# Two transformer layers with cross-attention and mixture-of-experts feed-forward

A Trainium2 kernel in raw Bass, and a series of changes to it. Each change is traced through the code, then its result is given.

`build` works in stages: a setup block loads constants, and each layer then runs attention, slot assignment (`slots`), its inversion into `token_of_slot` (`invert`) and the experts. The engines of a stage run software-pipelined loops in parallel and are ordered by semaphore counts; the waits that close an engine's part of a block stand before every engine's work in the next block. Most buffers are carved afresh for each stage from one SBUF tensor, `arena`, of 15904 float32 words per partition, while the expert weights lie in `W`. In `experts0`, Pool gathers rows of `ts`, TensorE transposes and multiplies them, ScalarE and VectorE form the gated hidden rows, and `sp` stores results to `ys`. The expert biases are split into three BF16 parts, written to `bias_parts` in DRAM, and read back as `b12`, which a matmul against ones adds to each product.

## The inputs

The reference program's inputs, by name, type and shape:

~~~text
x: float32 [128, 64, 128]
ctx_1024: float32 [128, 64, 128]
mask_BxS2_bf0: bool [128, 64]
L0_xattn_Wq: float32 [128, 128]
L0_xattn_bq: float32 [128]
L0_xattn_Wk: float32 [128, 128]
L0_xattn_bk: float32 [128]
L0_xattn_Wv: float32 [128, 128]
L0_xattn_bv: float32 [128]
L0_xattn_Wo: float32 [128, 128]
L0_xattn_bo: float32 [128]
L0_ffn_norm_scale: float32 [128]
L0_ffn_gate_w: float32 [32, 128]
L0_ffn_gate_b: float32 [32]
L0_ffn_w1: float32 [32, 256, 128]
L0_ffn_b1: float32 [32, 256]
L0_ffn_w2: float32 [32, 128, 128]
L0_ffn_b2: float32 [32, 128]
L1_xattn_Wq: float32 [128, 128]
L1_xattn_bq: float32 [128]
L1_xattn_Wk: float32 [128, 128]
L1_xattn_bk: float32 [128]
L1_xattn_Wv: float32 [128, 128]
L1_xattn_bv: float32 [128]
L1_xattn_Wo: float32 [128, 128]
L1_xattn_bo: float32 [128]
L1_ffn_gate_w: float32 [8, 128]
L1_ffn_w1: float32 [8, 352, 128]
L1_ffn_w3: float32 [8, 352, 128]
L1_ffn_w2: float32 [8, 128, 352]
~~~

## The kernel

This version passes the check below. Parts that the changes do not touch are left out, as marked.

~~~python
from contextlib import ExitStack
from functools import partial
import concourse.bass as bass
from concourse import mybir
F32 = mybir.dt.float32
BF16 = mybir.dt.bfloat16
F16 = mybir.dt.float16
I32 = mybir.dt.int32
U32 = mybir.dt.uint32
U8 = mybir.dt.uint8
ALU = mybir.AluOpType
ACT = mybir.ActivationFunctionType
AX = mybir.AxisListType
P = 128
B, S, D = 128, 64, 128
HEADS = 16
HD = D // HEADS
TOKENS = B * S
TILES = TOKENS // P
ITERS = TILES // 2
UNITS = 4
SCALE = float(HD) ** -0.5
EPS = 1e-5
MASKED = -1e30
E0, K0, F0 = 32, 4, 128
E1, K1, F1 = 8, 2, 352
F1_BLOCKS = [128, 128, 96]
GROUP = 4
SLOT_TILES = [TOKENS * K0 // P + E0, TOKENS * K1 // P + 2 * E1]
HALF_SLOT_TILES = SLOT_TILES[1] // 2
SUM_FROM = HALF_SLOT_TILES // GROUP + 2
RING = 4
STORE_LAG = 6
LIMIT = 7.0
ARENA = 15904
# ... lines 36 to 49 left out
def build(nc, a, out, ts, ys, bias_parts):
    with ExitStack() as ctx:
        def sb(name, shape, dt=F32):
            return ctx.enter_context(nc.sbuf_tensor(name, shape, dt))
        def sem(name):
            return ctx.enter_context(nc.semaphore(name))
        bank = [ctx.enter_context(nc.psum_tensor(f"bank{i}", [P, 512], F32)) for i in range(8)]
        X = sb("X", [P, TILES, D])
        token_of_slot = sb("token_of_slot", [P, SLOT_TILES[0]], I32)
        W = sb("W", [P, E0 * 3 * F0])
# ... lines 60 to 70 left out
        cos = sb("cos", [P, S])
        sin = sb("sin", [P, S])
        ones_f = sb("ones_f", [P, 1])
        power = sb("power", [P, 2])
        Wm = sb("Wm", [P, 10, D])
        bias_t = sb("bias_t", [P, 8])
        bias_r = sb("bias_r", [P, 3, D])
        gate_w = sb("gate_w", [P, E0 + E1])
        gate_b = sb("gate_b", [P, E0])
        Vbd = [sb(f"Vbd{q}", [P, 8, 4, 2, HD + 1]) for q in range(2)]
        arena = sb("arena", [P, ARENA])
        place = [0]
        def carve(width, dt=F32):
            lo = place[0]
            place[0] += width if dt in (F32, I32, U32) else (width + 1) // 2
            assert place[0] <= ARENA, place[0]
            v = arena[:, lo:place[0]]
            return v if dt == F32 else v.bitcast(dt)
        def carve2(width, dt=F32):
            return [carve(width, dt) for _ in range(2)]
        W0a = W[:, 0:E0 * 256].rearrange("p (e f) -> p e f", e=E0)
        W0b = W[:, E0 * 256:E0 * 384].rearrange("p (e f) -> p e f", e=E0)
        W1a = W[:, 0:E1 * 704].rearrange("p (e f) -> p e f", e=E1)
        W1b = W[:, E1 * 704:E1 * 1088].rearrange("p (e f) -> p e f", e=E1)
        expert_in = sem("expert_in")
        const_in = sem("const_in")
        setup_dve = sem("setup_dve")
        setup_pool = sem("setup_pool")
        N_CONST = 22
        wide_t = carve(P)
        mask_u8 = arena[0:2, 256:256 + TILES * S // 4].bitcast(U8)
        with nc.Block() as block:
            @block.sync
            def _(sp):
                row = lambda x: x.rearrange("(a n) -> a n", a=1).broadcast_to([P, D])
                col = lambda x: x.rearrange("(n a) -> n a", a=1)
                loads = [(ident[:], a["ident"]), (head_of[:], a["head_of"]), (wide_t, a["before"]),
                         (cos[:], a["cos"]), (sin[:], a["sin"]), (gate_w[:, 0:E0], a["gate0"]),
                         (gate_w[:, E0:E0 + E1], a["gate1"]),
                         (Wm[:].rearrange("p w d -> p (w d)").rearrange("p (w d) -> p w d", w=10), a["proj"]),
                         (gate_b[:], a["L0_ffn_gate_b"].rearrange("(a n) -> a n", a=1).broadcast_to([P, E0])),
                         (mask_u8.rearrange("b (i s) -> b i s", i=TILES),
                          a["mask"].rearrange("(i b) s -> b i s", b=2)),
                         (arena[0:2, 4096:4096 + P], a["seq_of"])]
                for n, name in enumerate(("L0_xattn_bq", "L0_xattn_bk", "L1_xattn_bq", "L1_xattn_bk", "bqr", "bkr",
                                          "L0_xattn_bv", "L1_xattn_bv")):
                    loads.append((bias_t[:, n:n + 1], col(a[name])))
                for n, name in enumerate(("L0_xattn_bo", "L0_ffn_norm_scale", "L1_xattn_bo")):
                    loads.append((bias_r[:, n, :], row(a[name])))
                assert len(loads) == N_CONST
                for dst, src in loads:
                    sp.dma_start(dst, src).then_inc(const_in, 16)
                sp.dma_start(W0a, a["w1_0"]).then_inc(expert_in, 16)
                sp.dma_start(W0b, a["w2_0"]).then_inc(expert_in, 16)
            @block.vector
            def _(dve):
                nc.vector.memset(ones_b[:], 1.0)
                nc.vector.memset(ones_f[:], 1.0)
                nc.vector.memset(power[:], -0.5)
                dve.wait_ge(const_in, 16 * N_CONST)
                nc.vector.tensor_copy(before[:], wide_t)
                nc.vector.tensor_copy(seq_of[:], arena[0:2, 4096:4096 + P])
                nc.vector.tensor_scalar(mask_rows[:].rearrange("b i s -> b (i s)"), mask_u8, MASKED, None,
                                        ALU.mult).then_inc(setup_dve, 1)
                dve.wait_ge(setup_dve, 1)
            @block.gpsimd
            def _(pool):
                for q in range(2):
                    nc.gpsimd.memset(Vbd[q][:], 0.0).then_inc(setup_pool, 1)
                pool.wait_ge(setup_pool, 2)
                for q in range(2):
                    nc.gpsimd.memset(Vbd[q][0:64, :, :, 0, HD:HD + 1], 1.0)
                    nc.gpsimd.memset(Vbd[q][64:128, :, :, 1, HD:HD + 1], 1.0).then_inc(setup_pool, 1)
                pool.wait_ge(setup_pool, 4)
        x_rows = a["x"].rearrange("b s d -> (b s) d").rearrange("(i p) d -> p i d", p=P)
        ctx_rows = a["ctx_1024"].rearrange("b s d -> (b s) d").rearrange("(i p) d -> p i d", p=P)
        ts_rows = ts.rearrange("(i p) d -> p i d", p=P)
        ys_rows = ys.rearrange("(g c p) d -> g p c d", c=GROUP, p=P)
# ... lines 149 to 159 left out
        def attention(layer):
            place[0] = 0
            ctx_t = carve2(2 * D)
            xn = carve2(2 * D)
            CX = carve2(4 * D)
# ... lines 165 to 172 left out
            AO = carve2(2 * HEADS * (HD + 1))
# ... lines 174 to 179 left out
            tT = carve2(2 * D)
            lg, tp, ta = carve2(2 * (E1 if layer else E0)), carve2(16), carve2(16, U32)
            small = {n: carve2(w) for n, w in (("st_a", 12), ("mv_a", 4), ("ve_a", 2), ("rs_a", 2), ("st_r", 12),
                                               ("mv_r", 4), ("ve_r", 2), ("rs_r", 2), ("ms", 2), ("ms1", 2),
# ... lines 184 to 188 left out
            bv, bo = bias_t[:, 6 + layer:7 + layer], bias_r[:, 2 * layer, :]
            n_e = E1 if layer else E0
            gw = gate_w[:, E0:E0 + E1] if layer else gate_w[:, 0:E0]
            S_, T_, O_, M_, P_ = bank[0:2], bank[2:4], bank[4:6], bank[6], bank[7]
            base = layer * ITERS
            def tiles(buf, i):
                return buf[:, bass.ds(i.n * 2, 2), :]
            def bodies(eng, body):
                at = lambda n: body(Step(0, n, base), lambda k: 0 <= n + k < ITERS)
                for n in range(-4, 4):
                    at(n)
                with eng.Fori(2, (ITERS - 4) // 2) as m:
                    for c in range(2):
                        body(Step(m, c, base), lambda k: True)
                for n in range(ITERS - 4, ITERS + 3):
                    at(n)
            with nc.Block() as block:
                @block.vector
                def _(dve):
                    for q in range(2):
                        nc.vector.memset(Qz[q], 0.0).then_inc(s["q_zero"], 1)
                    dve.wait_ge(s["q_zero"], 2 * layer + 2)
            with nc.Block() as block:
                @block.sync
                def _(sp):
                    def load(i):
                        q = i.par
                        if not i.first(2):
                            sp.wait_ge(s["cx_psum"], i.g - 1)
                        if not layer:
                            sp.dma_start(tiles(X, i), x_rows[:, bass.ds(i.n * 2, 2), :]).then_inc(x_in[q], 16)
                        sp.dma_start(ctx_t[q].rearrange("p (i d) -> p i d", i=2),
                                     ctx_rows[:, bass.ds(i.n * 2, 2), :]).then_inc(ctx_in[q], 16)
                    def store(i):
                        sp.wait_ge(s["t_ready"], i.g + 1)
                        sp.dma_start(ts_rows[:, bass.ds(i.n * 2, 2), :],
                                     t[i.par].rearrange("p (i d) -> p i d", i=2)).then_inc(t_stored[i.par], 16)
                    for n in range(STORE_LAG):
                        load(Step(0, n, base))
                    if layer:
                        sp.dma_start(W1a, a["w13_1"]).then_inc(expert_in, 16)
                        sp.dma_start(W1b, a["w2_1"]).then_inc(expert_in, 16)
                    with sp.Fori(STORE_LAG // 2, ITERS // 2) as m:
                        for c in range(2):
                            load(Step(m, c, base))
                            store(Step(m, c - STORE_LAG, base))
                    for n in range(ITERS - STORE_LAG, ITERS):
                        store(Step(0, n, base))
                    for q in range(2):
                        sp.wait_ge(t_stored[q], 16 * (ITERS + base) // 2)
                @block.gpsimd
                def _(pool):
                    def gather(i, half):
                        q = i.par
                        if half == 0:
                            if not (isinstance(i.n, int) and i.n < 2):
                                pool.wait_ge(s["combined"], (i.n - 1) * K0)
                            nc.gpsimd.tensor_copy(gi[q].rearrange("p (i k) -> p i k", i=2),
                                                  tiles(slot, i)).then_inc(s["index_copied"], 1)
                            hold(pool, s["index_copied"], i.n + 1)
                        for k in range(half * K0, (half + 1) * K0):
                            nc.gpsimd.indirect_dma_start(
                                out=gb[q][:, k * D:(k + 1) * D], out_offset=None, in_=ys,
                                in_offset=bass.IndirectOffsetOnAxis(ap=gi[q][:, k:k + 1], axis=0),
                            ).then_inc(gathered[q], 16)
                    def scale_inputs(i):
                        ve, rs = small["ve_a"][i.par], small["rs_a"][i.par]
                        hold(pool, s["moments_a"], i.g + 1)
                        nc.gpsimd.tensor_scalar(ve, small["mv_a"][i.par].rearrange("p (i c) -> p i c", i=2)[:, :, 1],
# ... lines 258 to 317 left out
                def _(dve):
# ... lines 319 to 349 left out
                    def score_unit(i, r):
# ... lines 351 to 356 left out
                        nc.vector.tensor_tensor(Sc[r % 2].rearrange("p (h k) -> p h k", k=S), src,
                                                m8.unsqueeze(2).broadcast_to([P, 8, S]),
                                                ALU.subtract).then_inc(s["centred"], 1)
                    def read_logits(i):
                        dve.wait_ge(s["gate_psum"], i.g + 1)
# ... lines 362 to 479 left out
                @block.scalar
                def _(act):
                    def exps(i, r):
                        act.wait_ge(s["t_psum"], i.g * UNITS + r + 1)
                        nc.scalar.activation(Pt[r % 2], T_[r % 2][:, :], ACT.Exp, scale=SCALE
                                             ).then_inc(s["probs"], 1)
                    def projections(i):
                        if layer:
                            act.wait_ge(s["rope"], i.n + 1)
                        else:
                            act.wait_ge(s["qk_psum"], i.n + 1)
                            nc.scalar.activation(Kt[i.par], P_[:, 2 * D:4 * D], ACT.Identity, bias=bk
                                                 ).then_inc(s["keys"], 1)
# ... lines 493 to 500 left out
                    def place_values(i):
                        act.wait_ge(s["v_psum"], i.g + 1)
                        for u in range(2):
                            rows = slice(64 * u, 64 * u + 64)
# ... lines 505 to 507 left out
                    def copy_outputs(i):
                        act.wait_ge(s["o_psum"], i.g + 1)
                        for w in range(2):
                            for b in range(2):
# ... lines 512 to 517 left out
                    def body(i, on):
                        ex, nx, pv, pp = i.at(2), i.at(1), i.at(-1), i.at(-2)
                        if on(0):
                            exps(i, 0)
                        if on(1) and not layer:
                            projections(nx)
                        if on(0):
                            exps(i, 1)
                        if on(1):
                            place_values(nx)
                        if on(1) and layer:
                            projections(nx)
                        if on(0):
                            exps(i, 2)
                        if on(-1):
                            act.wait_ge(s["ot_psum"], pv.g + 1)
                            nc.scalar.activation(aoT[pv.par], P_[:, 0:2 * D], ACT.Identity, bias=bv
                                                 ).then_inc(s["ot"], 1)
                        if on(0):
                            exps(i, 3)
                        if on(-2):
                            act.wait_ge(s["tt_psum"], pp.g + 1)
                            nc.scalar.activation(tT[pp.par], M_[:, 0:2 * D], ACT.Copy).then_inc(s["tt"], 1)
                        if on(2):
                            act.wait_ge(s["cx_psum"], ex.g + 1)
                            nc.scalar.activation(CX[ex.par], M_[:, :], ACT.Copy).then_inc(s["cx"], 1)
                        if on(0):
                            copy_outputs(i)
# ... lines 546 to 675 left out
                            for w in range(2):
                                last = nc.tensor.transpose(M_[:, w * P:(w + 1) * P],
                                                           t[pp.par][:, w * P:(w + 1) * P], ident[:])
                            last.then_inc(s["tt_psum"], 1)
                        if on(0):
                            values(i, 3)
                        if on(2):
                            inputs(ex)
                    bodies(pe, body)
        combine_step = sem("combine_step")
        chain = sem("chain")
        chained = [0]
        hot = sem("hot")
        ranks = sem("ranks")
        expo = sem("expo")
        at_least = sem("at_least")
        owner = sem("owner")
        slot_iota = sem("slot_iota")
        b_in, b_moved = sem("b_in"), sem("b_moved")
        def slots(layer):
            E, K = (2 * E1, K1) if layer else (E0, K0)
            NT = SLOT_TILES[layer]
            TE = TILES * E
            chunks = TE // 512
            place[0] = 0
            oh = [carve(TE, BF16) for _ in range(K)]
            CT, INC, POS = (carve(TE) for _ in range(3))
            TMP = CT
            iota_e = carve(E)
            at_f = carve(TILES * K)
            expw = carve(TILES * K)
            wsum = carve(TILES)
            wrec = carve(TILES)
            count = carve(E)
            count_i = carve(E, I32)
            padded = carve(E)
            pad_end = carve(E)
# ... lines 713 to 722 left out
            ik = lambda v: v.rearrange("p (i k) -> p i k", k=K)
            with nc.Block() as block:
                @block.gpsimd
                def _(pool):
                    nc.gpsimd.iota(iota_e, pattern=[[1, E]], base=0, channel_multiplier=0,
                                   allow_small_or_imprecise_dtypes=True).then_inc(slot_iota, 1)
                    nc.gpsimd.iota(start_of_tile, pattern=[[P, NT]], base=0, channel_multiplier=0,
                                   allow_small_or_imprecise_dtypes=True).then_inc(slot_iota, 1)
                @block.vector
                def _(dve):
# ... lines 733 to 737 left out
                    link(nc.vector.tensor_tensor(ik(expw), top[:, :, 0:K],
                                                 top[:, :, 0:1].broadcast_to([P, TILES, K]), ALU.subtract))
                    dve.wait_ge(slot_iota, 5 * layer + 2)
                    if layer:
# ... lines 742 to 761 left out
                    nc.vector.tensor_copy(count[:, 0:1], ends[:, 0:1])
                    link(nc.vector.tensor_tensor(count[:, 1:E], ends[:, 1:E], ends[:, 0:E - 1], ALU.subtract))
                    link(nc.vector.tensor_scalar(count_i, count, float(P - 1), None, ALU.add))
                    link(nc.vector.tensor_scalar(count_i, count_i, -P, None, ALU.bitwise_and))
# ... lines 766 to 773 left out
                    nc.vector.tensor_scalar(ge[0:E, :], start_of_tile[0:E, :], my_end[0:E, :], None,
                                            ALU.is_ge).then_inc(at_least, 1)
                    link(nc.vector.tensor_tensor(INC, INC, CT, ALU.subtract))
                    link(nc.vector.tensor_tensor(ei(INC), ei(INC), shift.unsqueeze(2).broadcast_to([P, E, TILES]),
                                                 ALU.add))
# ... lines 779 to 797 left out
                    for c in reversed(range(GROUP - 1)):
                        link(nc.vector.scalar_tensor_tensor(word, word, float(E0), digit[:, :, c:c + 1], ALU.mult,
                                                            ALU.add))
                    link(nc.vector.tensor_copy(group_experts[0:1, 0:NT // GROUP], word_f[0:1, :]))
                @block.scalar
                def _(act):
                    act.wait_ge(chain, chained_before + 1)
                    nc.scalar.activation(expw, expw, ACT.Exp).then_inc(expo, 1)
                @block.tensor
                def _(pe):
                    for k in range(K):
                        pe.wait_ge(hot, layer * K0 + k + 1)
                        for c in range(chunks):
                            nc.tensor.matmul(bank[c][:, :], before[:], oh[k][:, 512 * c:512 * c + 512],
                                             start=(k == 0), stop=(k == K - 1))
                            last = nc.tensor.matmul(bank[4 + c][:, :], ones_b[:], oh[k][:, 512 * c:512 * c + 512],
                                                    start=(k == 0), stop=(k == K - 1))
                    last.then_inc(ranks, 1)
                    pe.wait_ge(at_least, layer + 1)
                    nc.tensor.matmul(bank[7][0:1, 0:NT], ones_b[0:E, 0:1], ge[0:E, :], start=True, stop=True
                                     ).then_inc(owner, 1)
# ... lines 819 to 822 left out
        def invert(layer):
            K = K1 if layer else K0
            NT = SLOT_TILES[layer]
            base = layer * TILES
            place[0] = 0
            high_i, low_i = carve(TILES * K, I32), carve(TILES * K, I32)
            high, low = carve(TILES * K), carve(TILES * K)
            iota_s = carve(NT, F16)
            row_of = carve(1)
            tile_first = carve(TILES)
            hot_a, hot_b, by_row, by_tile = ([carve(K * w, BF16) for _ in range(RING)] for w in (NT, P, P, P))
            total = bank[0]
            ik = lambda v: v.rearrange("p (i k) -> p i k", k=K)
            def tiles_of(eng, body):
                for c in range(RING):
                    body(c, c)
                with eng.Fori(1, TILES // RING - 1) as m:
                    for c in range(RING):
                        body(m * RING + c, c)
                for c in range(RING):
                    body(TILES - RING + c, c)
            with nc.Block() as block:
                @block.gpsimd
                def _(pool):
                    nc.gpsimd.iota(iota_s, pattern=[[1, NT]], base=0, channel_multiplier=0,
                                   allow_small_or_imprecise_dtypes=True).then_inc(slot_iota, 1)
                    nc.gpsimd.iota(row_of, pattern=[[0, 1]], base=0, channel_multiplier=1,
                                   allow_small_or_imprecise_dtypes=True).then_inc(slot_iota, 1)
                    nc.gpsimd.iota(tile_first, pattern=[[P, TILES]], base=0, channel_multiplier=0,
                                   allow_small_or_imprecise_dtypes=True).then_inc(slot_iota, 1)
                @block.vector
                def _(dve):
                    nc.vector.tensor_scalar(ik(high_i), slot[:, :, 0:K], 7, None, ALU.arith_shift_right)
                    nc.vector.tensor_scalar(ik(low_i), slot[:, :, 0:K], P - 1, None, ALU.bitwise_and
                                            ).then_inc(split, 1)
                    dve.wait_ge(split, 2 * layer + 1)
                    nc.vector.tensor_copy(high, high_i)
                    nc.vector.tensor_copy(low, low_i).then_inc(split, 1)
                    dve.wait_ge(split, 2 * layer + 2)
                    dve.wait_ge(slot_iota, 5 * layer + 5)
                    def body(i, c):
                        if not (isinstance(i, int) and i < RING):
                            dve.wait_ge(summed, i + base - RING + 1)
                        for part, w, hot, done in ((low, P, hot_b, hot_low), (high, NT, hot_a, hot_high)):
                            for k in range(K):
                                last = nc.vector.tensor_scalar(hot[c][:, k * w:(k + 1) * w], iota_s[:, 0:w],
                                                               part[:, bass.ds(i * K + k, 1)], None, ALU.is_equal)
                            last.then_inc(done, 1)
                    tiles_of(dve, body)
                    dve.wait_ge(summed, TILES * (layer + 1))
                    nc.vector.tensor_copy(token_of_slot[:, 0:NT], total[:, 0:NT])
                @block.scalar
                def _(act):
                    def body(i, c):
                        act.wait_ge(hot_low, i + base + 1)
                        nc.scalar.activation(by_row[c], hot_b[c], ACT.Copy, scale=row_of)
                        nc.scalar.activation(by_tile[c], hot_b[c], ACT.Copy,
                                             scale=tile_first[:, bass.ds(i, 1)]).then_inc(scaled, 1)
                    tiles_of(act, body)
                @block.tensor
                def _(pe):
                    def body(i, c):
                        pe.wait_ge(hot_high, i + base + 1)
                        pe.wait_ge(scaled, i + base + 1)
                        at = (lambda n: isinstance(i, int) and i == n)
                        for k in range(K):
                            for rows in (by_row, by_tile):
                                last = nc.tensor.matmul(total[:, 0:NT], rows[c][:, k * P:(k + 1) * P],
                                                        hot_a[c][:, k * NT:(k + 1) * NT],
                                                        start=at(0) and k == 0 and rows is by_row,
                                                        stop=at(TILES - 1) and k == K - 1 and rows is by_tile)
                        last.then_inc(summed, 1)
                    tiles_of(pe, body)
# ... lines 896 to 939 left out
        def group_loop(eng, lo, hi, body):
            with eng.Fori(lo // 2, hi // 2) as m:
                for c in range(2):
                    body(m, c)
        def gather_and_store(block, XE, YE, groups, base, final=None):
            gi = carve2(GROUP, I32)
            def in_order(eng, step):
# ... lines 947 to 958 left out
            def _(pool):
                def gather(i, j):
                    q = i.par
                    if not i.first(2):
                        pool.wait_ge(e["xt_psum"], i.g - 1)
                    nc.gpsimd.tensor_copy(gi[q], token_of_slot[:, bass.ds(i.n * GROUP, GROUP)]
                                          ).then_inc(e["index"], 1)
                    hold(pool, e["index"], i.g + 1)
                    for c in range(GROUP):
                        nc.gpsimd.indirect_dma_start(
                            out=XE[q][:, c * D:(c + 1) * D], out_offset=None, in_=ts,
                            in_offset=bass.IndirectOffsetOnAxis(ap=gi[q][:, c:c + 1], axis=0),
                        ).then_inc(slots_in[q], 16)
                    if j is not None:
                        if j.first(1):
                            for r in range(2):
                                pool.wait_ge(results_out[r], 16 * (HALF_SLOT_TILES // GROUP + base) // 2)
                        final_gather(pool, j, final[0], final[1])
                in_order(pool, gather)
            @block.sync
            def _(sp):
                def store(i, j):
                    if j is not None:
                        final_store(sp, j, final[2])
                    sp.wait_ge(e["y"], i.g + 1)
                    sp.dma_start(ys_rows[bass.ds(i.n, 1)].rearrange("a p c d -> p (a c) d"),
                                 YE[i.par].rearrange("p (c d) -> p c d", c=GROUP)
                                 ).then_inc(results_out[i.par], 16)
                in_order(sp, store)
                for q in range(2):
                    sp.wait_ge(results_out[q], 16 * (groups + base) // 2)
                    if final:
                        sp.wait_ge(stored[q], 16 * ITERS // 4)
        def pipeline(eng, groups, base, body):
# ... lines 993 to 995 left out
            for n in (1, 2, 3):
                body(at(n), True, True, True)
            with eng.Fori(2, groups // 2 - 1) as m:
                for c in range(2):
                    body(Step(m, c, base), True, True, True)
            body(at(groups - 2), True, True, True)
            body(at(groups - 1), False, True, True)
            body(at(groups), False, False, True)
        def transposed_rows(i, pe, XE, A_):
            pe.wait_ge(slots_in[i.par], (i.half + i.base // 2 + 1) * 16 * GROUP)
            if not i.first(2):
                pe.wait_ge(e["xt"], i.g - 1)
            for c in range(GROUP):
                last = nc.tensor.transpose(A_[i.par][:, c * P:(c + 1) * P], XE[i.par][:, c * P:(c + 1) * P], ident[:])
            last.then_inc(e["xt_psum"], 1)
        def word_of(register):
            return nc.tensor.snap(register, min_val=0, max_val=E0 ** GROUP - 1)
        def digits(word, experts):
            return [nc.s_assert_within(word // E0 ** c % E0, 0, experts - 1,
                                       skip_runtime_bounds_check_because="each is clamped to the experts when packed")
                    for c in range(GROUP)]
        def experts0():
            groups = SLOT_TILES[0] // GROUP
            place[0] = 0
            XE, XT, GL, LN, HA, AT, YE = (carve2(GROUP * D) for _ in range(7))
            AG = GL
            b12 = carve(E0 * 384, BF16)[0:3, :].rearrange("r (e f) -> r e f", e=E0)
            A_, H_, C_, Y_ = bank[0:2], bank[2:6], bank[6], bank[7]
            part_f, rest = HA[0][0:E0, 0:384], AT[0][0:E0, 0:384]
            parts = [XE[0], XE[1], XT[0]]
            parts = [p.bitcast(BF16)[0:E0, 0:384] for p in parts]
            with nc.Block() as block:
                @block.sync
                def _(sp):
                    sp.dma_start(part_f[:, 0:256], a["b1_0"]).then_inc(b_in, 16)
                    sp.dma_start(part_f[:, 256:384], a["L0_ffn_b2"]).then_inc(b_in, 16)
                    for n in range(3):
                        sp.wait_ge(b_moved, 1 + 2 * n if n < 2 else 4)
                        sp.dma_start(bias_parts[n], parts[n]).then_inc(b_in, 16)
                    sp.wait_ge(b_in, 80)
                    sp.dma_start(b12, bias_parts).then_inc(b_in, 16)
                    sp.wait_ge(b_in, 96)
                    sp.wait_ge(expert_in, 32)
                @block.vector
                def _(dve):
                    dve.wait_ge(b_in, 32)
                    nc.vector.tensor_copy(parts[0], part_f).then_inc(b_moved, 1)
                    dve.wait_ge(b_moved, 1)
                    nc.vector.tensor_tensor(rest, part_f, parts[0], ALU.subtract).then_inc(b_moved, 1)
                    dve.wait_ge(b_moved, 2)
                    nc.vector.tensor_copy(parts[1], rest).then_inc(b_moved, 1)
                    dve.wait_ge(b_moved, 3)
                    nc.vector.tensor_tensor(parts[2], rest, parts[1], ALU.subtract).then_inc(b_moved, 1)
            with nc.Block() as block:
                gather_and_store(block, XE, YE, groups, 0)
                @block.tensor
                def _(pe):
                    held = [ctx.enter_context(pe.register(f"experts{q}")) for q in range(2)]
                    def hidden(i, half, own):
                        if half == 0:
                            pe.wait_ge(e["xt"], i.g + 1)
                        if not i.first(2):
                            pe.wait_ge(e["clipped"], (i.g - 2) * 2 + half + 1)
                        pe.nop(nofuse=True)
                        for c in (2 * half, 2 * half + 1):
                            x_e = own[c]
                            h = H_[2 * i.par + half][:, 256 * (c % 2):256 * (c % 2) + 256]
                            nc.tensor.matmul(h, ones_b[0:3, :], b12[:, bass.ds(x_e, 1), 0:256], start=True, stop=False,
                                             skip_group_check=True)
                            last = nc.tensor.matmul(h, XT[i.par][:, c * P:(c + 1) * P], W0a[:, bass.ds(x_e, 1), :],
                                                    start=False, stop=True, skip_group_check=True)
                        last.then_inc(e["h_psum"], 1)
                    def body(i, ahead, main, behind):
                        nx, pv = i.at(1), i.at(-1)
                        own = digits(word_of(held[i.par]), E0) if main else None
                        if ahead:
                            transposed_rows(nx, pe, XE, A_)
                        if main:
                            hidden(i, 0, own)
                        if behind:
# ... lines 1076 to 1078 left out
                            for c in range(GROUP):
                                last = nc.tensor.transpose(C_[:, c * P:(c + 1) * P],
                                                           HA[pv.par][:, c * P:(c + 1) * P], ident[:])
                            last.then_inc(e["ht_psum"], 1)
                        if main:
                            hidden(i, 1, own)
                        own_before = digits(word_of(held[pv.par]), E0) if behind else None
                        if ahead:
                            pe.reg_load(held[nx.par], group_experts[0:1, bass.ds(nx.n, 1)])
                        if behind:
# ... lines 1089 to 1092 left out
                            for c in range(GROUP):
                                x_e = own_before[c]
                                y = Y_[:, c * P:(c + 1) * P]
                                nc.tensor.matmul(y, ones_b[0:3, :], b12[:, bass.ds(x_e, 1), 256:384], start=True,
                                                 stop=False, skip_group_check=True)
                                last = nc.tensor.matmul(y, AT[pv.par][:, c * P:(c + 1) * P],
                                                        W0b[:, bass.ds(x_e, 1), :], start=False, stop=True,
                                                        skip_group_check=True)
                            last.then_inc(e["y_psum"], 1)
                    pipeline(pe, groups, 0, body)
                @block.scalar
                def _(act):
                    def body(i, ahead, main, behind):
                        nx, pv = i.at(1), i.at(-1)
                        if ahead:
                            act.wait_ge(e["xt_psum"], nx.g + 1)
                            nc.scalar.activation(XT[nx.par], A_[nx.par][:, :], ACT.Copy).then_inc(e["xt"], 1)
                        if behind:
                            act.wait_ge(e["ht_psum"], pv.g + 1)
                            nc.scalar.activation(AT[pv.par], C_[:, :], ACT.Copy).then_inc(e["ht"], 1)
                        if main:
                            act.wait_ge(e["clipped"], i.g * 2 + 2)
                            nc.scalar.activation(AG[i.par], GL[i.par], ACT.Gelu_apprx_sigmoid).then_inc(e["gated"], 1)
                    pipeline(act, groups, 0, body)
                @block.vector
                def _(dve):
                    def body(i, ahead, main, behind):
                        pv = i.at(-1)
                        if main:
                            for half in range(2):
                                dve.wait_ge(e["h_psum"], i.g * 2 + half + 1)
                                h = H_[2 * i.par + half][:, :].rearrange("p (c u f) -> p c u f", c=2, u=2)
                                at = slice(half * 256, half * 256 + 256)
                                nc.vector.tensor_scalar(GL[i.par][:, at].rearrange("p (c f) -> p c f", c=2),
                                                        h[:, :, 0, :], LIMIT, None, ALU.min)
                                nc.vector.tensor_scalar(LN[i.par][:, at].rearrange("p (c f) -> p c f", c=2),
                                                        h[:, :, 1, :], LIMIT, -LIMIT, ALU.min, ALU.max
                                                        ).then_inc(e["clipped"], 1)
                            dve.wait_ge(e["gated"], i.g + 1)
                            dve.wait_ge(e["clipped"], i.g * 2 + 2)
                            nc.vector.scalar_tensor_tensor(HA[i.par], LN[i.par], 1.0, AG[i.par], ALU.add, ALU.mult
                                                           ).then_inc(e["hidden"], 1)
                        if behind:
                            dve.wait_ge(e["y_psum"], pv.g + 1)
                            if not pv.first(2):
                                dve.wait_ge(results_out[pv.par], pv.half * 16)
                            nc.vector.tensor_copy(YE[pv.par], Y_[:, :]).then_inc(e["y"], 1)
                    pipeline(dve, groups, 0, body)
        def experts1():
# ... lines 1142 to 1144 left out
            XE, XT, YE = (carve2(GROUP * D) for _ in range(3))
            SI, HM = carve2(F1), carve2(F1)
            AT = carve2(3 * P)
            final = final_buffers()
            A_, H_, C_, Y_ = bank[0], bank[1:5], bank[5], bank[6:8]
            with nc.Block() as block:
# ... lines 1151 to 1227 left out
                @block.scalar
                def _(act):
                    def body(i, c, lag1, lag2, main, ahead):
                        if main:
                            act.wait_ge(e1["h1_psum"], i.n * GROUP + c + 1)
                            nc.scalar.activation(SI[c % 2], H_[2 * (c % 2)][:, 0:F1], ACT.Silu
                                                 ).then_inc(e1["silu1"], 1)
                        if lag1:
                            j, d = back(i, c, 1)
                            count = j.n * GROUP + d
                            act.wait_ge(e1["ht1_psum"], count + 1)
                            nc.scalar.activation(AT[d % 2][:, 0:2 * P], C_[:, 0:2 * P], ACT.Copy)
                            nc.scalar.activation(AT[d % 2][0:96, 2 * P:3 * P], C_[0:96, 2 * P:3 * P], ACT.Copy
                                                 ).then_inc(e1["ht1"], 1)
                        if ahead:
                            nx = i.at(1)
                            act.wait_ge(e["xt_psum"], nx.g + 1)
                            nc.scalar.activation(XT[nx.par], A_[:, :], ACT.Copy).then_inc(e["xt"], 1)
                    tiles_of(act, body)
                @block.vector
                def _(dve):
                    def body(i, c, lag1, lag2, main, ahead):
                        if main:
                            dve.wait_ge(e1["silu1"], i.n * GROUP + c + 1)
                            nc.vector.tensor_tensor(HM[c % 2], H_[2 * (c % 2) + 1][:, 0:F1], SI[c % 2], ALU.mult
                                                    ).then_inc(e1["hidden1"], 1)
                        if lag2:
                            j, d = back(i, c, 2)
                            if d == GROUP - 1:
                                dve.wait_ge(e1["y1_psum"], j.n + 1)
                                if not (isinstance(j.n, int) and j.n < 2):
                                    dve.wait_ge(results_out[j.par], (j.half + base // 2) * 16)
                                nc.vector.tensor_copy(YE[j.par], Y_[j.par][:, :]).then_inc(e["y"], 1)
                        if sums[0] and c == GROUP - 1:
                            final_add(dve, Step(i.m, i.c - SUM_FROM), final[0], final[2])
                    tiles_of(dve, body)
# ... lines 1264 to 1268 left out
                def _(pool):
                    group_loop(pool, ITERS // 2, ITERS, lambda m, c: final_gather(pool, Step(m, c), gb, gi))
                @block.vector
                def _(dve):
                    group_loop(dve, ITERS // 2, ITERS, lambda m, c: final_add(dve, Step(m, c), gb, res))
                @block.sync
                def _(sp):
                    group_loop(sp, ITERS // 2, ITERS, lambda m, c: final_store(sp, Step(m, c), res))
                    for q in range(2):
                        sp.wait_ge(stored[q], 16 * ITERS // 2)
# ... lines 1279 to 1289 left out
def kernel(**inputs):
# ... lines 1291 to 1325 left out
    args = {n: nc.dram_tensor("in_" + n, v.shape, mybir.dt.from_np(v.dtype), kind="ExternalInput").ap()
            for n, v in arrays.items()}
    out = nc.dram_tensor("out_x", (B, S, D), F32, kind="ExternalOutput").ap()
    ts = nc.dram_tensor("expert_rows", (TOKENS, D), F32, kind="Internal").ap()
    ys = nc.dram_tensor("slot_results", (SLOT_TILES[0] * P, D), F32, kind="Internal").ap()
    parts = nc.dram_tensor("bias_parts", (3, E0, 3 * F0), BF16, kind="Internal").ap()
# ... lines 1332 to 1335 left out
~~~

## The check

Each version is built for the chip and then run in the instruction-level simulator with its race detector on. The run must end, and the outputs must be finite and agree with the reference within bounds. A version can fail by a data race (a PSUM bank conflict among them), a semaphore race, a deadlock, NaN or inf, wrong values, a read of memory that it has not written, or a refusal by the build. The simulator fills memory that was never written with NaN and refuses most reads of bytes that still belong to an earlier tile.

## Change 1, to the kernel above

~~~diff
--- before.py
+++ after.py
@@ -86,6 +86,8 @@
             assert place[0] <= ARENA, place[0]
             v = arena[:, lo:place[0]]
             return v if dt == F32 else v.bitcast(dt)
+        b12_words = E0 * 3 * F0 // 2
+        b12 = arena[0:3, ARENA - b12_words:ARENA].bitcast(BF16).rearrange("r (e f) -> r e f", e=E0)
         def carve2(width, dt=F32):
             return [carve(width, dt) for _ in range(2)]
         W0a = W[:, 0:E0 * 256].rearrange("p (e f) -> p e f", e=E0)
@@ -94,12 +96,23 @@
         W1b = W[:, E1 * 704:E1 * 1088].rearrange("p (e f) -> p e f", e=E1)
         expert_in = sem("expert_in")
         const_in = sem("const_in")
+        b_in, b_moved = sem("b_in"), sem("b_moved")
         setup_dve = sem("setup_dve")
         setup_pool = sem("setup_pool")
         N_CONST = 22
         wide_t = carve(P)
         mask_u8 = arena[0:2, 256:256 + TILES * S // 4].bitcast(U8)
+        part_f, rest = (arena[0:E0, at:at + 3 * F0] for at in (5120, 5632))
+        parts = [arena[0:E0, at:at + 3 * F0 // 2].bitcast(BF16) for at in (6144, 6400, 6656)]
         with nc.Block() as block:
+            @block.scalar
+            def _(act):
+                act.dma_start(part_f[:, 0:2 * F0], a["b1_0"]).then_inc(b_in, 16)
+                act.dma_start(part_f[:, 2 * F0:3 * F0], a["L0_ffn_b2"]).then_inc(b_in, 16)
+                for n, moved in enumerate((1, 3, 4)):
+                    act.wait_ge(b_moved, moved)
+                    act.dma_start(bias_parts[n], parts[n]).then_inc(b_in, 16)
+                act.wait_ge(b_in, 80)
             @block.sync
             def _(sp):
                 row = lambda x: x.rearrange("(a n) -> a n", a=1).broadcast_to([P, D])
@@ -127,6 +140,14 @@
                 nc.vector.memset(ones_b[:], 1.0)
                 nc.vector.memset(ones_f[:], 1.0)
                 nc.vector.memset(power[:], -0.5)
+                dve.wait_ge(b_in, 32)
+                nc.vector.tensor_copy(parts[0], part_f).then_inc(b_moved, 1)
+                dve.wait_ge(b_moved, 1)
+                nc.vector.tensor_tensor(rest, part_f, parts[0], ALU.subtract).then_inc(b_moved, 1)
+                dve.wait_ge(b_moved, 2)
+                nc.vector.tensor_copy(parts[1], rest).then_inc(b_moved, 1)
+                dve.wait_ge(b_moved, 3)
+                nc.vector.tensor_tensor(parts[2], rest, parts[1], ALU.subtract).then_inc(b_moved, 1)
                 dve.wait_ge(const_in, 16 * N_CONST)
                 nc.vector.tensor_copy(before[:], wide_t)
                 nc.vector.tensor_copy(seq_of[:], arena[0:2, 4096:4096 + P])
@@ -236,6 +257,8 @@
                         store(Step(0, n, base))
                     for q in range(2):
                         sp.wait_ge(t_stored[q], 16 * (ITERS + base) // 2)
+                    if layer:
+                        sp.wait_ge(expert_in, 64)
                 @block.gpsimd
                 def _(pool):
                     def gather(i, half):
@@ -691,7 +714,6 @@
         at_least = sem("at_least")
         owner = sem("owner")
         slot_iota = sem("slot_iota")
-        b_in, b_moved = sem("b_in"), sem("b_moved")
         def slots(layer):
             E, K = (2 * E1, K1) if layer else (E0, K0)
             NT = SLOT_TILES[layer]
@@ -1019,33 +1041,8 @@
             place[0] = 0
             XE, XT, GL, LN, HA, AT, YE = (carve2(GROUP * D) for _ in range(7))
             AG = GL
-            b12 = carve(E0 * 384, BF16)[0:3, :].rearrange("r (e f) -> r e f", e=E0)
             A_, H_, C_, Y_ = bank[0:2], bank[2:6], bank[6], bank[7]
-            part_f, rest = HA[0][0:E0, 0:384], AT[0][0:E0, 0:384]
-            parts = [XE[0], XE[1], XT[0]]
-            parts = [p.bitcast(BF16)[0:E0, 0:384] for p in parts]
-            with nc.Block() as block:
-                @block.sync
-                def _(sp):
-                    sp.dma_start(part_f[:, 0:256], a["b1_0"]).then_inc(b_in, 16)
-                    sp.dma_start(part_f[:, 256:384], a["L0_ffn_b2"]).then_inc(b_in, 16)
-                    for n in range(3):
-                        sp.wait_ge(b_moved, 1 + 2 * n if n < 2 else 4)
-                        sp.dma_start(bias_parts[n], parts[n]).then_inc(b_in, 16)
-                    sp.wait_ge(b_in, 80)
-                    sp.dma_start(b12, bias_parts).then_inc(b_in, 16)
-                    sp.wait_ge(b_in, 96)
-                    sp.wait_ge(expert_in, 32)
-                @block.vector
-                def _(dve):
-                    dve.wait_ge(b_in, 32)
-                    nc.vector.tensor_copy(parts[0], part_f).then_inc(b_moved, 1)
-                    dve.wait_ge(b_moved, 1)
-                    nc.vector.tensor_tensor(rest, part_f, parts[0], ALU.subtract).then_inc(b_moved, 1)
-                    dve.wait_ge(b_moved, 2)
-                    nc.vector.tensor_copy(parts[1], rest).then_inc(b_moved, 1)
-                    dve.wait_ge(b_moved, 3)
-                    nc.vector.tensor_tensor(parts[2], rest, parts[1], ALU.subtract).then_inc(b_moved, 1)
+            assert place[0] <= ARENA - b12_words
             with nc.Block() as block:
                 gather_and_store(block, XE, YE, groups, 0)
                 @block.tensor
~~~

The change moves the split of the expert biases into `bias_parts` to the setup block, fixes `b12` at the top of `arena`, removes the opening block of `experts0`, and adds a wait on `expert_in` in layer 1's attention. Two things are to be checked: whether `b12` is loaded from `bias_parts` before `hidden` reads it, and whether a wait on `expert_in` precedes the reads of `W0a` and `W0b`.

`b12` is now a view of words 9760 to 15903 of `arena` (15904 less `b12_words` 6144) on partitions 0 to 2. In setup, two loads and three stores of 16 each bring `b_in` to 80. The removed block of `experts0` held the only `sp.dma_start(b12, bias_parts)`, and no line takes its place.

`slots(0)` carves its float32 `POS` over words 8192 to 10239, `invert(0)` ends at word 6608, and `experts0` itself carves to 7167. The matmuls on `ones_b[0:3, :]` thus read other stages' float32 halves as BF16, or words never written. One non-finite sum over a column of `b12` reaches all 128 rows of its product.

No wait on `expert_in` precedes `hidden` now. `sp` issued `W0a` and `W0b` before the stores to `ts`, which span 128 partitions and so 16 engines. The Trainium skill ("DMA: Bandwidth & Descriptors") lands an engine's increment after all its earlier writes, and `sp` waits for 256 on each `t_stored`. The weights are ordered; the biases were never loaded.

Verdict: it produces NaN or inf.

Result: the version produced NaN or inf.

~~~text
NonfiniteError: unnamed has 128 nonfinite elements, 0.78125%
~~~

## Change 2, to the kernel above

~~~diff
--- before.py
+++ after.py
@@ -86,6 +86,8 @@
             assert place[0] <= ARENA, place[0]
             v = arena[:, lo:place[0]]
             return v if dt == F32 else v.bitcast(dt)
+        b12_words = E0 * 3 * F0 // 2
+        b12 = arena[0:3, ARENA - b12_words:ARENA].bitcast(BF16).rearrange("r (e f) -> r e f", e=E0)
         def carve2(width, dt=F32):
             return [carve(width, dt) for _ in range(2)]
         W0a = W[:, 0:E0 * 256].rearrange("p (e f) -> p e f", e=E0)
@@ -94,6 +96,7 @@
         W1b = W[:, E1 * 704:E1 * 1088].rearrange("p (e f) -> p e f", e=E1)
         expert_in = sem("expert_in")
         const_in = sem("const_in")
+        b_in, b_moved = sem("b_in"), sem("b_moved")
         setup_dve = sem("setup_dve")
         setup_pool = sem("setup_pool")
         N_CONST = 22
@@ -236,6 +239,8 @@
                         store(Step(0, n, base))
                     for q in range(2):
                         sp.wait_ge(t_stored[q], 16 * (ITERS + base) // 2)
+                    if layer:
+                        sp.wait_ge(expert_in, 64)
                 @block.gpsimd
                 def _(pool):
                     def gather(i, half):
@@ -691,7 +696,6 @@
         at_least = sem("at_least")
         owner = sem("owner")
         slot_iota = sem("slot_iota")
-        b_in, b_moved = sem("b_in"), sem("b_moved")
         def slots(layer):
             E, K = (2 * E1, K1) if layer else (E0, K0)
             NT = SLOT_TILES[layer]
@@ -842,6 +846,13 @@
                 for c in range(RING):
                     body(TILES - RING + c, c)
             with nc.Block() as block:
+                if not layer:
+                    assert place[0] <= ARENA - b12_words
+                    @block.sync
+                    def _(sp):
+                        sp.dma_start(b12, bias_parts).then_inc(b_in, 16)
+                        sp.wait_ge(b_in, 96)
+                        sp.wait_ge(expert_in, 32)
                 @block.gpsimd
                 def _(pool):
                     nc.gpsimd.iota(iota_s, pattern=[[1, NT]], base=0, channel_multiplier=0,
@@ -1019,33 +1030,8 @@
             place[0] = 0
             XE, XT, GL, LN, HA, AT, YE = (carve2(GROUP * D) for _ in range(7))
             AG = GL
-            b12 = carve(E0 * 384, BF16)[0:3, :].rearrange("r (e f) -> r e f", e=E0)
             A_, H_, C_, Y_ = bank[0:2], bank[2:6], bank[6], bank[7]
-            part_f, rest = HA[0][0:E0, 0:384], AT[0][0:E0, 0:384]
-            parts = [XE[0], XE[1], XT[0]]
-            parts = [p.bitcast(BF16)[0:E0, 0:384] for p in parts]
-            with nc.Block() as block:
-                @block.sync
-                def _(sp):
-                    sp.dma_start(part_f[:, 0:256], a["b1_0"]).then_inc(b_in, 16)
-                    sp.dma_start(part_f[:, 256:384], a["L0_ffn_b2"]).then_inc(b_in, 16)
-                    for n in range(3):
-                        sp.wait_ge(b_moved, 1 + 2 * n if n < 2 else 4)
-                        sp.dma_start(bias_parts[n], parts[n]).then_inc(b_in, 16)
-                    sp.wait_ge(b_in, 80)
-                    sp.dma_start(b12, bias_parts).then_inc(b_in, 16)
-                    sp.wait_ge(b_in, 96)
-                    sp.wait_ge(expert_in, 32)
-                @block.vector
-                def _(dve):
-                    dve.wait_ge(b_in, 32)
-                    nc.vector.tensor_copy(parts[0], part_f).then_inc(b_moved, 1)
-                    dve.wait_ge(b_moved, 1)
-                    nc.vector.tensor_tensor(rest, part_f, parts[0], ALU.subtract).then_inc(b_moved, 1)
-                    dve.wait_ge(b_moved, 2)
-                    nc.vector.tensor_copy(parts[1], rest).then_inc(b_moved, 1)
-                    dve.wait_ge(b_moved, 3)
-                    nc.vector.tensor_tensor(parts[2], rest, parts[1], ALU.subtract).then_inc(b_moved, 1)
+            assert place[0] <= ARENA - b12_words
             with nc.Block() as block:
                 gather_and_store(block, XE, YE, groups, 0)
                 @block.tensor
~~~

The change fixes `b12` at the top of `arena`, loads it from `bias_parts` in layer 0's `invert`, removes the opening block of `experts0`, and adds an `expert_in` wait in layer 1's attention. Two things are to be checked: whether `bias_parts` is written before the load of `b12` reads it, and whether the increments of `b_in` reach the 96 that `sp` waits for.

The only writes of `bias_parts` were the three `sp.dma_start(bias_parts[n], parts[n])` in the opening block of `experts0`. The diff removes them together with the four vector instructions that filled `rest` and `parts`, and the setup block receives no counterpart. `bias_parts` is an `Internal` DRAM tensor of shape (3, 32, 384), so no input fills it either.

In layer 0's `invert`, the first instruction of `sp` is `sp.dma_start(b12, bias_parts)`, with no wait in front of it. Its whole source is memory that was never written, which the simulator fills with NaN. On a chip the biases would be whatever that memory held.

`b_in` has one increment left in the program, the 16 of this load. `sp.wait_ge(b_in, 96)` asks for 80 more, which the removed two loads and three stores used to supply, so `sp` would stand there for good. That is a second fault. The load stands before the wait and reads its source first, so the unwritten values are met first.

Verdict: it produces NaN or inf.

Result: the version produced NaN or inf.

~~~text
NonfiniteError: bias_parts has 36864 nan elements, 100%
~~~

## Change 3, to the kernel above

~~~diff
--- before.py
+++ after.py
@@ -86,6 +86,8 @@
             assert place[0] <= ARENA, place[0]
             v = arena[:, lo:place[0]]
             return v if dt == F32 else v.bitcast(dt)
+        b12_words = E0 * 3 * F0 // 2
+        b12 = arena[0:3, ARENA - b12_words:ARENA].bitcast(BF16).rearrange("r (e f) -> r e f", e=E0)
         def carve2(width, dt=F32):
             return [carve(width, dt) for _ in range(2)]
         W0a = W[:, 0:E0 * 256].rearrange("p (e f) -> p e f", e=E0)
@@ -94,12 +96,23 @@
         W1b = W[:, E1 * 704:E1 * 1088].rearrange("p (e f) -> p e f", e=E1)
         expert_in = sem("expert_in")
         const_in = sem("const_in")
+        b_in, b_moved = sem("b_in"), sem("b_moved")
         setup_dve = sem("setup_dve")
         setup_pool = sem("setup_pool")
         N_CONST = 22
         wide_t = carve(P)
         mask_u8 = arena[0:2, 256:256 + TILES * S // 4].bitcast(U8)
+        part_f, rest = (arena[0:E0, at:at + 3 * F0] for at in (5120, 5632))
+        parts = [arena[0:E0, at:at + 3 * F0 // 2].bitcast(BF16) for at in (6144, 6400, 6656)]
         with nc.Block() as block:
+            @block.scalar
+            def _(act):
+                act.dma_start(part_f[:, 0:2 * F0], a["b1_0"]).then_inc(b_in, 16)
+                act.dma_start(part_f[:, 2 * F0:3 * F0], a["L0_ffn_b2"]).then_inc(b_in, 16)
+                for n, moved in enumerate((1, 3, 4)):
+                    act.wait_ge(b_moved, moved)
+                    act.dma_start(bias_parts[n], parts[n]).then_inc(b_in, 16)
+                act.wait_ge(b_in, 80)
             @block.sync
             def _(sp):
                 row = lambda x: x.rearrange("(a n) -> a n", a=1).broadcast_to([P, D])
@@ -127,6 +140,14 @@
                 nc.vector.memset(ones_b[:], 1.0)
                 nc.vector.memset(ones_f[:], 1.0)
                 nc.vector.memset(power[:], -0.5)
+                dve.wait_ge(b_in, 32)
+                nc.vector.tensor_copy(parts[0], part_f).then_inc(b_moved, 1)
+                dve.wait_ge(b_moved, 1)
+                nc.vector.tensor_tensor(rest, part_f, parts[0], ALU.subtract).then_inc(b_moved, 1)
+                dve.wait_ge(b_moved, 2)
+                nc.vector.tensor_copy(parts[1], rest).then_inc(b_moved, 1)
+                dve.wait_ge(b_moved, 3)
+                nc.vector.tensor_tensor(parts[2], rest, parts[1], ALU.subtract).then_inc(b_moved, 1)
                 dve.wait_ge(const_in, 16 * N_CONST)
                 nc.vector.tensor_copy(before[:], wide_t)
                 nc.vector.tensor_copy(seq_of[:], arena[0:2, 4096:4096 + P])
@@ -236,6 +257,8 @@
                         store(Step(0, n, base))
                     for q in range(2):
                         sp.wait_ge(t_stored[q], 16 * (ITERS + base) // 2)
+                    if layer:
+                        sp.wait_ge(expert_in, 64)
                 @block.gpsimd
                 def _(pool):
                     def gather(i, half):
@@ -691,7 +714,6 @@
         at_least = sem("at_least")
         owner = sem("owner")
         slot_iota = sem("slot_iota")
-        b_in, b_moved = sem("b_in"), sem("b_moved")
         def slots(layer):
             E, K = (2 * E1, K1) if layer else (E0, K0)
             NT = SLOT_TILES[layer]
@@ -842,6 +864,13 @@
                 for c in range(RING):
                     body(TILES - RING + c, c)
             with nc.Block() as block:
+                if not layer:
+                    assert place[0] <= ARENA - b12_words
+                    @block.sync
+                    def _(sp):
+                        sp.dma_start(b12, bias_parts).then_inc(b_in, 16)
+                        sp.wait_ge(b_in, 96)
+                        sp.wait_ge(expert_in, 32)
                 @block.gpsimd
                 def _(pool):
                     nc.gpsimd.iota(iota_s, pattern=[[1, NT]], base=0, channel_multiplier=0,
@@ -1019,33 +1048,8 @@
             place[0] = 0
             XE, XT, GL, LN, HA, AT, YE = (carve2(GROUP * D) for _ in range(7))
             AG = GL
-            b12 = carve(E0 * 384, BF16)[0:3, :].rearrange("r (e f) -> r e f", e=E0)
             A_, H_, C_, Y_ = bank[0:2], bank[2:6], bank[6], bank[7]
-            part_f, rest = HA[0][0:E0, 0:384], AT[0][0:E0, 0:384]
-            parts = [XE[0], XE[1], XT[0]]
-            parts = [p.bitcast(BF16)[0:E0, 0:384] for p in parts]
-            with nc.Block() as block:
-                @block.sync
-                def _(sp):
-                    sp.dma_start(part_f[:, 0:256], a["b1_0"]).then_inc(b_in, 16)
-                    sp.dma_start(part_f[:, 256:384], a["L0_ffn_b2"]).then_inc(b_in, 16)
-                    for n in range(3):
-                        sp.wait_ge(b_moved, 1 + 2 * n if n < 2 else 4)
-                        sp.dma_start(bias_parts[n], parts[n]).then_inc(b_in, 16)
-                    sp.wait_ge(b_in, 80)
-                    sp.dma_start(b12, bias_parts).then_inc(b_in, 16)
-                    sp.wait_ge(b_in, 96)
-                    sp.wait_ge(expert_in, 32)
-                @block.vector
-                def _(dve):
-                    dve.wait_ge(b_in, 32)
-                    nc.vector.tensor_copy(parts[0], part_f).then_inc(b_moved, 1)
-                    dve.wait_ge(b_moved, 1)
-                    nc.vector.tensor_tensor(rest, part_f, parts[0], ALU.subtract).then_inc(b_moved, 1)
-                    dve.wait_ge(b_moved, 2)
-                    nc.vector.tensor_copy(parts[1], rest).then_inc(b_moved, 1)
-                    dve.wait_ge(b_moved, 3)
-                    nc.vector.tensor_tensor(parts[2], rest, parts[1], ALU.subtract).then_inc(b_moved, 1)
+            assert place[0] <= ARENA - b12_words
             with nc.Block() as block:
                 gather_and_store(block, XE, YE, groups, 0)
                 @block.tensor
~~~

The change moves the bias split to the setup block and the load of a fixed `b12` to layer 0's `invert`, removes the opening block of `experts0`, and adds an `expert_in` wait in layer 1's attention. Two things are to be checked: whether `b12` stays intact in `arena` from its load to its last read, and whether the `b_in` and `b_moved` counts order every step of the split and load.

`b12` covers words 9760 to 15903 on partitions 0 to 2, and `sp` fills it during `invert(0)`. That stage carves 6609 words, which its assert checks against 9760. `experts0` then carves seven pairs of 512 words, 7168 in all, and `gi` adds 8. No buffer of either stage reaches `b12`, so it is intact through the last `y` matmul. `slots(0)` did carve `POS` up to word 10239, but its blocks end before the load.

In setup, `dve.wait_ge(b_in, 32)` needs both loads of `part_f`, and nothing else can raise `b_in` before the first copy. `b_moved` counts `parts[0]`, `rest`, `parts[1]`, `parts[2]`, and `act` waits for 1, 3 and 4, so each store follows its part. The scratch at words 5120 to 6847 clears `wide_t`, the mask (256 to 1279) and `seq_of` (4096 to 4223).

`act.wait_ge(b_in, 80)` closes 32 plus 48 inside setup, so `bias_parts` is complete before the load. That load makes 96, which `sp` awaits with `expert_in` at 32 before `experts0` starts.

Verdict: it passes the check.

Result: the version passed the check.

## Change 4, on top of change 3

~~~diff
--- before.py
+++ after.py
@@ -257,8 +257,6 @@
                         store(Step(0, n, base))
                     for q in range(2):
                         sp.wait_ge(t_stored[q], 16 * (ITERS + base) // 2)
-                    if layer:
-                        sp.wait_ge(expert_in, 64)
                 @block.gpsimd
                 def _(pool):
                     def gather(i, half):
~~~

The change removes the wait of `sp` for `expert_in` to reach 64 at the end of layer 1's attention. Two things are to be checked: whether another wait orders the loads of `W1a` and `W1b` before the matmuls of `experts1` read them, and whether the remaining waits on `t_stored` cover every store to `ts` that later gathers read.

`sp` issues `W1a` and `W1b` in layer 1's attention after six context loads and before any store of that layer. Every one of those stores to `ts` follows on the same queue and spans 128 partitions on both sides, so it runs on 16 engines. The Trainium skill ("DMA: Bandwidth & Descriptors") states that an engine's completion increment is a strongly ordered write, landing only after every earlier write of that engine. Once the stores have counted in full, both weight loads have landed on all 16 engines. The `t_stored` waits close the part of `sp` in this block, so they stand before the matmuls of `experts1`.

The stores of a layer are steps 0 to 25 in the loop, 13 trips of two, and 26 to 31 after it: 32, or 16 per parity. Two layers give 32 stores of 16 on each semaphore, 512. With `base` 32, `16 * (ITERS + base) // 2` is 512 as well, so both waits need every store. Later gathers from `ts` read finished rows.

Verdict: it passes the check.

Result: the version passed the check.
